# A change to a kernel

A Trainium2 kernel in raw Bass. Each change is traced through the code before it is run; then its result is given, and at the end why.

## The inputs

From the reference program:

~~~python
kernel_name = 'mk_conv_attn_hybrid_d2_conv_nchw256_r4_a270c8'
~~~

The reference program's inputs, by name, type and shape:

~~~text
x: float32 [4, 64, 16, 16]
L0_conv_ln2d_w: float32 [64]
L0_conv_ln2d_b: float32 [64]
L0_conv_inproj_w: float32 [64, 64]
L0_conv_inproj_b: float32 [64]
L0_conv_dw2d_w: float32 [64, 3, 3]
L0_conv_dw2d_b: float32 [64]
L0_conv_ssm_ln_w: float32 [64]
L0_conv_ssm_ln_b: float32 [64]
L0_conv_ssm_in_w: float32 [256, 64]
L0_conv_ssm_in_b: float32 [256]
L0_conv_ssm_dw_w: float32 [128, 3]
L0_conv_ssm_dw_b: float32 [128]
L0_conv_ssm_out_w: float32 [64, 128]
L0_conv_ssm_out_b: float32 [64]
L0_conv_outproj_w: float32 [64, 64]
L0_conv_outproj_b: float32 [64]
L1_attn_W_qkv: float32 [192, 64]
L1_attn_b_qkv: float32 [192]
L1_attn_kln_w: float32 [16, 1, 4]
L1_attn_kln_b: float32 [16, 1, 4]
L1_attn_vln_w: float32 [16, 1, 4]
L1_attn_vln_b: float32 [16, 1, 4]
L1_attn_W_proj: float32 [64, 64]
L1_attn_b_proj: float32 [64]
L1_ffn_Wg: float32 [64, 8]
L1_ffn_bg: float32 [8]
L1_ffn_W1: float32 [8, 64, 256]
L1_ffn_b1: float32 [8, 256]
L1_ffn_W2: float32 [8, 256, 64]
L1_ffn_b2: float32 [8, 64]
~~~

## The kernel

This version passes the check below. Parts that the changes do not touch are left out, as marked.

~~~python
from contextlib import ExitStack
import concourse.bass as bass
from concourse import mybir
F32 = mybir.dt.float32
F32R = mybir.dt.float32r
BF16 = mybir.dt.bfloat16
I32 = mybir.dt.int32
ALU = mybir.AluOpType
ACT = mybir.ActivationFunctionType
AX = mybir.AxisListType
LN_EPS_CONV = 1e-6
LN_EPS_TOKEN = 1e-5
STD_EPS_HEAD = 1e-5
TINY_VARIANCE = 1e-19
# ... lines 15 to 23 left out
def conv_attention_moe(nc: bass.Bass, a: dict, shapes: dict, out: bass.AP):
    B, C, H, W = shapes["x"]
    L = H * W
    P = 128
    PAIRS = B // 2
    T = L // P
    HID = shapes["L0_conv_ssm_in_w"][0] // 2
    HEADS, _, HC = shapes["L1_attn_kln_w"]
    E, _, FH = shapes["L1_ffn_W1"]
    CK = FH // P
# ... lines 34 to 36 left out
    PH = L + 2 * W
    assert 2 * C == P and HID == P and H == W and T == 2 and PAIRS == 2 and 2 * L == 512
    with ExitStack() as ctx:
        def sb(name, shape, dt=F32):
            return ctx.enter_context(nc.sbuf_tensor(name, shape, dt))
        def ps(name, shape, dt=F32):
            return ctx.enter_context(nc.psum_tensor(name, shape, dt))
        def sem(name):
            return ctx.enter_context(nc.semaphore(name))
        psT = ps("psT", [P, PAIRS, 512])
# ... lines 47 to 53 stand in the diff
        late = sb("late", [P, DW])
        x_sb = sb("x_sb", [P, PAIRS, L])
        w1_nat = sb("w1_nat", [P, E, FH])
        w2_sb = sb("w2_sb", [P, E * CK, C])
        in_raw = early[:, 0:P]
        vec = early[:, P:P + NVEC]
        sout_raw = ssm_in[:, 4, :]
# ... lines 61 to 71 left out
        warm = sb("warm", [P, 512], BF16)
        ident = sb("ident", [P, P])
# ... lines 74 to 84 left out
        kln_bL = sb("kln_bL", [P, 1])
        out_b = sb("out_b", [P, 1])
# ... lines 87 to 93 stand in the diff
        sout_w = sb("sout_w", [P, 3, P])
        sout_b = sb("sout_b", [P, 1])
        outproj_q = sb("outproj_q", [P, C])
# ... lines 97 to 99 left out
        kv_b = sb("kv_b", [P, 2 * P])
        w1_hl = sb("w1_hl", [P, E, FH], F32R)
# ... lines 102 to 111 stand in the diff
        y_sb = sb("y_sb", [P, PAIRS, L])
        gate_s = sb("gate_s", [P, PAIRS, 2, L])
# ... lines 114 to 120 left out
        x1 = sb("x1", [P, PAIRS, L])
        xa_c = sb("xa_c", [P, PAIRS, L])
# ... lines 123 to 139 left out
        t2 = sb("t2", [P, PAIRS, L])
# ... lines 141 to 165 left out
        hs = sb("hs", [P, RING, 2 * L])
        prod = sb("prod", [P, 4, L])
# ... lines 168 to 184 stand in the diff
            return ap.rearrange("p (q l) -> p q l", q=2)
        def cols(i, n=1):
            return vec[:, i:i + n]
        def hidden_bank(c):
            return (psA, psB)[c % 2][:, c // 2 % 2, :]
        def copies_bank(h):
            return (psM, psT)[h][:, h, :]
        block = ctx.enter_context(nc.Block())
        out_pairs = out.rearrange("(h q) c y x -> h (q c) (y x)", q=2)
# ... lines 194 to 204 stand in the diff
                sp.dma_start(out_pairs[h], fin[:, h, :]).then_inc(S["out_done"], 16)
            sp.wait_ge(S["out_done"], 16 * PAIRS)
        @block.gpsimd
        def _(pool):
            def identity():
                nc.gpsimd.memset(ident[:, :], 0.0).then_inc(S["ident0"], 1)
                pool.wait_ge(S["ident0"], 1)
                nc.gpsimd.affine_select(out=ident[:, :], in_=ident[:, :], compare_op=ALU.not_equal, fill=1.0, base=0,
                                        pattern=[[-1, P]], channel_multiplier=1).then_inc(S["ident_ok"], 1)
            def zero_borders():
                nc.gpsimd.memset(zpad[:, :, :, :], 0.0).then_inc(S["zeros_ok"], 1)
                nc.gpsimd.memset(u_sb[:, :, :, 0:1], 0.0).then_inc(S["zeros_ok"], 1)
                nc.gpsimd.memset(u_sb[:, :, :, PH - 1:PH], 0.0).then_inc(S["zeros_ok"], 1)
            def ones_everywhere():
                nc.gpsimd.memset(ones[:, :], 1.0).then_inc(S["ones_ok"], 1)
            def ones_in_first_row():
                nc.gpsimd.memset(first_row[:, :], 0.0).then_inc(S["row0"], 1)
                pool.wait_ge(S["row0"], 1)
                nc.gpsimd.memset(first_row[0:1, :], 1.0).then_inc(S["row_ok"], 1)
                pool.wait_ge(S["row_ok"], 1)
            def ones_beside_values():
                nc.gpsimd.memset(kv_n[:, :, :, 2 * P:2 * P + 1], 1.0).then_inc(S["ones_ok"], 1)
            def small_constants():
                nc.gpsimd.memset(minus_half[:, :], -0.5).then_inc(S["half_ok"], 1)
                nc.gpsimd.iota(rev8[:, :], pattern=[[-1, E]], base=E, channel_multiplier=0,
                               allow_small_or_imprecise_dtypes=True).then_inc(S["rev_ok"], 1)
            def mask_of_heads():
                hm = head_mask[:, :].rearrange("p (g d) -> p g d", d=HC)
                nc.gpsimd.memset(head_mask[:, :], 1.0 / L).then_inc(S["mask0"], 1)
                pool.wait_ge(S["mask0"], 1)
# ... lines 235 to 241 left out
            def gate_pickers():
# ... lines 243 to 250 left out
                for q in range(2):
                    nc.gpsimd.tensor_copy(pick_q[:, :, q, :], spread[:, :, q:q + 1].to_broadcast([6 * E, E, C]))\
                        .then_inc(S["pickq_ok"], 1)
                pool.wait_ge(S["pickq_ok"], 2)
            def identity_in_bf16():
                pool.wait_ge(S["ident_ok"], 1)
                nc.gpsimd.tensor_copy(ident_bf[:, :], ident[:, :]).then_inc(S["bf_ok"], 1)
            def ssm_out_weights():
                pool.wait_ge(S["early_in"], 16)
                pool.wait_ge(S["ssm_in"], 16)
                for tap, (fwd, bwd) in enumerate(((0, 2), (1, 1), (2, 0))):
                    for d, k in enumerate((fwd, bwd)):
                        nc.gpsimd.tensor_scalar(sout_w[:, tap, d * C:(d + 1) * C], sout_raw[:, d * C:(d + 1) * C],
                                                cols(V_SSM_DW + k), None, ALU.mult).then_inc(S["sout_w_ok"], 1)
            def wrap_columns(h):
                pool.wait_ge(S["u_ok"], h + 1)
                pool.wait_ge(S["zeros_ok"], 3)
                nc.gpsimd.tensor_copy(u_sb[:, h, :, 1:W], u_sb[:, h, :, L:L + W - 1]).then_inc(S["u_left"], 1)
                nc.gpsimd.tensor_copy(u_sb[:, h, :, L + W:L + 2 * W - 1],
                                      u_sb[:, h, :, W + 1:2 * W]).then_inc(S["u_right"], 1)
                pool.wait_ge(S["u_right"], h + 1)
            def bad_dirs(h, k):
                pool.wait_ge(S["dirs_ok"], 2 * h + k + 1)
                nc.gpsimd.tensor_scalar(dirs_bad[:, h, k, :], dirs[:, h, k, :], 0.0, 0.0, ALU.mult, ALU.add)\
                    .then_inc(S["dbad_ok"], 1)
                pool.wait_ge(S["dbad_ok"], 2 * h + k + 1)
            def bad_out(h):
                pool.wait_ge(S["o_ok"], h + 1)
                nc.gpsimd.tensor_scalar(o_bad[:, h, :], o_sb[:, h, :], 0.0, 0.0, ALU.mult, ALU.add)\
                    .then_inc(S["obad_ok"], 1)
# ... lines 281 to 297 stand in the diff
                if i % (E // 2) == 0:
                    pool.wait_ge(S["t2_ok"], h + 1)
                    nc.gpsimd.tensor_tensor(acc[:, h, 0, :], t2[:, h, :], prod[:, 0, :], ALU.add).then_inc(S["acc_ok"], 1)
                    nc.gpsimd.tensor_copy(acc[:, h, 1, :], prod[:, 1, :]).then_inc(S["acc_ok"], 1)
                else:
                    pool.wait_ge(S["acc_ok"], 2 * i)
                    nc.gpsimd.tensor_tensor(acc[:, h, :, :], acc[:, h, :, :], prod[:, 2 * i % 4:2 * i % 4 + 2, :],
                                            ALU.add).then_inc(S["acc_ok"], 2)
# ... lines 306 to 333 left out
            accumulate(6)
        @block.scalar
# ... lines 336 to 349 stand in the diff
                nc.scalar.activation(conv_diag[:, i, :], ident[:, :], ACT.Copy, scale=cols(V_CONV + PE_TAPS[i]))\
                    .then_inc(S["diag_ok"], 1)
            def in_weights():
                act.wait_ge(S["early_in"], 16)
                nc.scalar.activation(in_w[:, :], in_raw, ACT.Copy, scale=cols(V_LN0_W)).then_inc(S["in_w_ok"], 1)
            def in_bias():
# ... lines 356 to 367 stand in the diff
                nc.scalar.activation(ssm_w[:, :, :, :].rearrange("p g q o -> p (g q) o"), ssm_in[:, 0:4, :], ACT.Copy,
                                     scale=cols(V_LN1_W)).then_inc(S["ssm_w_ok"], 1)
            def ssm_biases():
                act.wait_ge(S["ssmb_ps"], 2)
                nc.scalar.activation(ssm_b[:, 0:1], psB[:, 1, 0:1], ACT.Identity, bias=cols(V_SSM_A_B))\
                             .then_inc(S["ssm_b_ok"], 1)
                nc.scalar.activation(ssm_b[:, 1:2], psB[:, 1, 1:2], ACT.Identity, bias=cols(V_SSM_G_B))\
                             .then_inc(S["ssm_b_ok"], 1)
                nc.scalar.activation(sout_b0[:, :], psB[:, 1, 2:3], ACT.Identity, bias=cols(V_SSM_OUT_B))\
# ... lines 377 to 380 left out
            def ssm_gate(h):
                act.wait_ge(S["ag_ps"], 2 * h + 1)
                act.wait_ge(S["ssm_b_ok"], 2)
                nc.scalar.activation(gate_s[:, h, :, :], per_q(psB[:, h, :]), ACT.Sigmoid, bias=ssm_b[:, 1:2])\
                    .then_inc(S["sig_ok"], 1)
            def w1_high(i):
                act.wait_ge(S["w1_in"], 16)
                nc.scalar.copy(w1_hl[:, 2 * i:2 * i + 2, :], w1_nat[:, 2 * i:2 * i + 2, :]).then_inc(S["w1h_ok"], 1)
            def gate_high():
                act.wait_ge(S["late_in"], 16)
                nc.scalar.copy(gate_hl[:, :], gate_w).then_inc(S["gateh_ok"], 1)
            def ssm_out(h, k):
                bank = (psA, psB)[k][:, h, :]
                act.wait_ge(S["dirs_ps"], 2 * h + k + 1)
                act.wait_ge(S["sout_b_ok"], 1)
                nc.scalar.activation(dirs[:, h, k, :], bank, ACT.Identity, bias=sout_b[:, 0:1],
                                     scale=1.0 / CLAMP).then_inc(S["dirs_ok"], 1)
# ... lines 398 to 410 left out
            def head_rstd(h):
                act.wait_ge(S["ss_ok"], h + 1)
                nc.scalar.activation(ss_ln[:, h, :], ss[:, h, :], ACT.Ln, scale=1.0 / (HC - 1),
                                     bias=TINY_VARIANCE).then_inc(S["ssln_ok"], 1)
# ... lines 415 to 417 left out
                nc.scalar.activation(std_ln[:, h, :], std[:, h, :], ACT.Ln, bias=STD_EPS_HEAD).then_inc(S["stdln_ok"], 1)
                act.wait_ge(S["stdln_ok"], h + 1)
                nc.scalar.activation(rinv[:, h, :], std_ln[:, h, :], ACT.Exp, scale=-1.0).then_inc(S["rinv_ok"], 1)
            def attention_weight(h):
                act.wait_ge(S["zT_ps"], 2 * h + 2)
                nc.scalar.copy(zT[:, h, :], psT[:, h, 0:P]).then_inc(S["zT_ok"], 1)
# ... lines 424 to 430 left out
            def token_high(h):
                act.wait_ge(S["xdup_ps"], h + 1)
                nc.scalar.copy(xh[:, h, :], copies_bank(h)).then_inc(S["xh_ok"], 1)
            def hidden_gelu(n):
# ... lines 435 to 437 left out
                nc.scalar.activation(hs[:, n % RING, :], hidden_bank(n), ACT.Gelu,
                                     bias=cols(V_B1 + n % (E * CK))).then_inc(S["h_ok"], 1)
            def gate_tanh(h):
                act.wait_ge(S["ld_ok"], h + 1)
                nc.scalar.activation(th[:, h, :, :], ld[:, h, :, :], ACT.Tanh, scale=0.5).then_inc(S["th_ok"], 1)
            conv_diagonal(0)
# ... lines 444 to 489 stand in the diff
            token_high(0)
            nc.scalar.preload_act_table_set("gelu_and_others")
# ... lines 492 to 529 left out
        @block.tensor
        def _(pe):
# ... lines 532 to 554 stand in the diff
                pe.wait_ge(S["early_in"], 16)
                pe.wait_ge(S["in_b_ok"], 1)
                for g in range(2):
                    m = nc.tensor.matmul(psB[:, 1, g:g + 1], ssm_in[:, 2 * g, :], cols(V_LN1_B), start=True, stop=True)
                m.then_inc(S["ssmb_ps"], 1)
                nc.tensor.matmul(psB[:, 1, 2:3], sout_raw, cols(V_SSM_DW_B), start=True, stop=True)\
                             .then_inc(S["ssmb_ps"], 1)
            def convolution(h):
                pe.wait_ge(S["z_ok"], h + 1)
                for i, tap in enumerate(PE_TAPS):
                    dy, dx = divmod(tap, 3)
                    pe.wait_ge(S["diag_ok"], i + 1)
                    m = nc.tensor.matmul(psA[:, h, 0:L].rearrange("p (y x) -> p y x", x=W), conv_diag[:, i, :],
# ... lines 568 to 574 stand in the diff
                for g, bank in ((1, psB), (0, psA)):
                    for q in range(2):
                        m = nc.tensor.matmul(bank[:, h, q * L:(q + 1) * L], ssm_w[:, g, q, :], norm_c[:, h, :],
                                             start=True, stop=True)
                    m.then_inc(S["ag_ps"], 1)
            def raster(h):
                bank = per_q(psA[:, h, :])
                pe.wait_ge(S["u_ok"], h + 1)
# ... lines 583 to 585 left out
                nc.tensor.matmul(bank[:, :, 0:L - 1], sout_w[:, 2, :], u_sb[:, h, :, W + 1:W + L], start=False,
                                 stop=True).then_inc(S["dirs_ps"], 1)
            def column(h):
                bank = per_q(psB[:, h, :])
                nc.tensor.matmul(bank, sout_w[:, 1, :], u_sb[:, h, :, W:W + L], start=True, stop=False)
                pe.wait_ge(S["u_left"], h + 1)
                nc.tensor.matmul(bank, sout_w[:, 0, :], u_sb[:, h, :, 0:L], start=False, stop=False)
                pe.wait_ge(S["u_right"], h + 1)
                nc.tensor.matmul(bank, sout_w[:, 2, :], u_sb[:, h, :, 2 * W:2 * W + L], start=False,
                                 stop=True).then_inc(S["dirs_ps"], 1)
            def outproj(h):
                pe.wait_ge(S["late_in"], 16)
                pe.wait_ge(S["outq_ok"], 1)
                nc.tensor.matmul(psM[:, h, 0:L], outproj_w, y_sb[:, h, :], start=True, stop=False)
                for k in range(2):
                    pe.wait_ge(S["dclean_ok"], 2 * h + k + 1)
                    for q in range(2):
                        m = nc.tensor.matmul(psM[q * C:(q + 1) * C, h, 0:L], outproj_q[:, :],
                                             dirs[:, h, k, q * L:(q + 1) * L], start=False, stop=(k == 1))
                m.then_inc(S["out_ps"], 1)
            def kv_bias_products(h):
                pe.wait_ge(S["kvb_ok"], 1)
                pe.wait_ge(S["row_ok"], 1)
                pe.wait_ge(S["dsign_ok"], 2 * h + 1)
# ... lines 610 to 616 stand in the diff
                                         start=False, stop=(t == T - 1))
                m.then_inc(S["kv_ps"], 1)
            def head_products(h):
                pe.wait_ge(S["kvn_ok"], h + 1)
                pe.wait_ge(S["ones_ok"], 2)
                for t in range(T):
                    nc.tensor.matmul(psA[:, h, 0:P + 1], kv_n[:, h, t, 0:P], kv_n[:, h, t, P:2 * P + 1],
# ... lines 624 to 628 left out
            def query_product(h):
                pe.wait_ge(S["heads_ok"], h + 1)
                nc.tensor.matmul(psA[:, h, P:2 * P], heads[:, h, :], q_w, start=True, stop=True)
                nc.tensor.matmul(psA[:, h, 2 * P:2 * P + 1], heads[:, h, :], cols(V_Q_B), start=True,
                                 stop=True).then_inc(S["yq_ps"], 1)
            def proj_product(h):
                pe.wait_ge(S["yq_ok"], 2 * h + 2)
                nc.tensor.matmul(psT[:, h, 0:P], yq[:, h, 0:P], proj_w, start=True, stop=True).then_inc(S["zT_ps"], 1)
                nc.tensor.matmul(psT[:, h, P:P + 1], proj_w, yq[:, h, P:P + 1], start=True,
                                 stop=True).then_inc(S["zT_ps"], 1)
            def attention(h):
                pe.wait_ge(S["zT_ok"], h + 1)
# ... lines 641 to 647 stand in the diff
                m.then_inc(S["xdup_ps"], 1)
            def logits(h):
# ... lines 650 to 652 left out
                for g in range(4):
                    for x_part in (xh, xl):
                        m = nc.tensor.matmul(psT[:, h, E * g:E * (g + 1)], x_part[:, h, g * P:(g + 1) * P], gate_hl[:, :],
                                             start=(x_part is xh), stop=(x_part is xl))
                m.then_inc(S["lg_ps"], 1)
            def hidden(n):
# ... lines 659 to 661 left out
                if n <= 1:
                    pe.wait_ge(S["yq_ok"], 2 * n + 2)
                    pe.wait_ge(S["dsign_ok"], 2 * n + 2)
# ... lines 665 to 672 left out
            def output(n):
                bank, c0 = output_slot(n)
                if n == 0:
                    pe.wait_ge(S["w2_in"], 16)
# ... lines 677 to 687 left out
            def gate_rows(h):
                pe.wait_ge(S["w3_ok"], h + 1)
                pe.wait_ge(S["bf_ok"], 1)
# ... lines 691 to 695 left out
            def spread_gates(i):
                h = i // (E // 2)
                pe.wait_ge(S["w3T_ok"], h + 1)
                pe.wait_ge(S["pickq_ok"], 2)
                if i:
                    pe.wait_ge(S["wbc_ok"], i)
                for g in range(2):
                    pick = pick_q[:, 2 * i % E + g, :, :].rearrange("r q c -> r (q c)")
                    m = nc.tensor.matmul(psT[:, h, g * L:(g + 1) * L], pick, w3T[:, h, :], start=True, stop=True)
                m.then_inc(S["wbc_ps"], 1)
            pe.wait_ge(S["warm_ok"], 1)
            keep_clock(9)
# ... lines 708 to 742 stand in the diff
            keep_clock(1)
# ... lines 744 to 752 stand in the diff
            keep_clock(1)
            head_products(1)
# ... lines 755 to 758 left out
            proj_product(1)
            hidden(1)
# ... lines 761 to 767 stand in the diff
            gate_rows(0)
            hidden(4)
# ... lines 770 to 800 left out
            spread_gates(7)
            output(14)
# ... lines 803 to 837 stand in the diff
                z = zpad[:, h, dy:dy + H, dx:dx + W]
                y = y_sb[:, h, :].rearrange("p (y x) -> p y x", x=W)
                w = cols(V_CONV + dve_taps[i])
                if i == 0:
                    dve.wait_ge(S["early_in"], 16)
                    dve.wait_ge(S["z_ok"], h + 1)
                    nc.vector.tensor_scalar(y, z, w, cols(V_CONV_B), ALU.mult, ALU.add).then_inc(Q["taps"][h], 1)
                else:
                    dve.wait_ge(Q["taps"][h], i)
                    nc.vector.scalar_tensor_tensor(out=y, in0=z, scalar=w, in1=y, op0=ALU.mult, op1=ALU.add)\
                        .then_inc(Q["taps"][h], 1)
            def conv_sum(h):
                dve.wait_ge(Q["taps"][h], len(dve_taps))
                dve.wait_ge(S["conv_ps"], h + 1)
                nc.vector.tensor_tensor(y_sb[:, h, :], psA[:, h, 0:L], y_sb[:, h, :], ALU.add).then_inc(S["y_ok"], 1)
            by_head = kvT.rearrange("p (h d) -> p h d", d=HC)
            by_head_b = kv_bias.rearrange("p (h d) -> p h d", d=HC)
            def weight_sums():
                dve.wait_ge(S["late_in"], 16)
                nc.vector.tensor_scalar(outproj_q[:, :], outproj_dup, 0.25 * CLAMP, None, ALU.mult)\
                             .then_inc(S["outq_ok"], 1)
                nc.vector.tensor_reduce(kv_gsum[:, :], by_head, AX.X, ALU.add).then_inc(S["kvg_ok"], 1)
                nc.vector.tensor_reduce(kv_bsum[:, :], by_head_b, AX.X, ALU.add).then_inc(S["kvbg_ok"], 1)
            def gated_u(h):
                dve.wait_ge(S["ag_ps"], 2 * h + 2)
                dve.wait_ge(S["ssm_b_ok"], 2)
                dve.wait_ge(S["sig_ok"], h + 1)
                nc.vector.scalar_tensor_tensor(out=u_sb[:, h, :, W:W + L], in0=per_q(psA[:, h, :]), scalar=ssm_b[:, 0:1],
                                               in1=gate_s[:, h, :, :], op0=ALU.add, op1=ALU.mult).then_inc(S["u_ok"], 1)
# ... lines 867 to 877 left out
            def ln_weights():
# ... lines 879 to 885 left out
                nc.vector.tensor_scalar(ln_kv[:, :], ln_v[:, :], cols(V_KLN_W), None, ALU.mult).then_inc(S["lnkv_ok"], 1)
                nc.vector.tensor_scalar(ln_kbv[:, :], ln_v[:, :], cols(V_KLN_B), None, ALU.mult).then_inc(S["lnkv_ok"], 1)
            def gate_low():
                dve.wait_ge(S["gateh_ok"], 1)
                nc.vector.tensor_tensor(gate_hl[C:P, :], gate_w[C:P, :], gate_hl[C:P, :].bitcast(F32),
                                        ALU.subtract).then_inc(S["gatel_ok"], 1)
            def w1_low(i):
                dve.wait_ge(S["w1h_ok"], i + 1)
                rows, experts = slice(C, P), slice(2 * i, 2 * i + 2)
                nc.vector.tensor_tensor(w1_hl[rows, experts, :], w1_nat[rows, experts, :],
                                        w1_hl[rows, experts, :].bitcast(F32), ALU.subtract).then_inc(S["w1l_ok"], 1)
            def clean_dirs(h, k):
                dve.wait_ge(S["dirs_ok"], 2 * h + k + 1)
                dve.wait_ge(S["dsign_ok"], 2 * h + k + 1)
# ... lines 900 to 906 left out
            def residual(h):
# ... lines 908 to 911 left out
                dve.wait_ge(S["olim_ok"], h + 1)
                dve.wait_ge(S["obad_ok"], h + 1)
# ... lines 914 to 920 stand in the diff
                dve.wait_ge(S["kvsq_ok"], h + 1)
                nc.vector.tensor_reduce(ss[:, h, :], kv_sq[:, h, :, :].rearrange("p t (h d) -> p (t h) d", d=HC),
                                        AX.X, ALU.add).then_inc(S["ss_ok"], 1)
            def kv_scaled(h):
                dve.wait_ge(S["rinv_ok"], h + 1)
                nc.vector.tensor_tensor(kv_n[:, h, :, 0:2 * P].rearrange("p t (h d) -> p t h d", d=HC),
                                        psA[:, h, :].rearrange("p (t h d) -> p t h d", t=T, d=HC),
                                        rinv[:, h, :].rearrange("p (t h) -> p t h", t=T).unsqueeze(3)
                                        .to_broadcast([P, T, 4 * HEADS, HC]), ALU.mult).then_inc(S["kvn_ok"], 1)
            def head_matrix(h):
# ... lines 931 to 934 left out
                nc.vector.tensor_tensor(heads1[:, h, :], psA[:, h, 0:P], ln_kv[:, :], ALU.mult).then_inc(S["h1_ok"], 1)
                nc.vector.tensor_tensor(heads3[:, h, :], psT[:, h, 0:P], ln_kbv[:, :], ALU.mult).then_inc(S["h3_ok"], 1)
                dve.wait_ge(S["ksum_ok"], h + 1)
                dve.wait_ge(S["h1_ok"], h + 1)
                nc.vector.scalar_tensor_tensor(out=heads2[:, h, :], in0=ln_vb[:, :], scalar=k_sum[:, h, :],
                                               in1=heads1[:, h, :], op0=ALU.mult, op1=ALU.add).then_inc(S["h2_ok"], 1)
# ... lines 941 to 944 left out
            def query_and_bias(h):
                dve.wait_ge(S["yq_ps"], h + 1)
                nc.vector.tensor_tensor(yq[:, h, 0:P], psA[:, h, P:2 * P], ident[:, :], ALU.add).then_inc(S["yq_ok"], 1)
                nc.vector.tensor_copy(yq[:, h, P:P + 1], psA[:, h, 2 * P:2 * P + 1]).then_inc(S["yq_ok"], 1)
# ... lines 949 to 951 left out
                nc.vector.tensor_tensor(t2[:, h, :], gelu_p[:, h, :], x1_xa[:, h, :], ALU.add).then_inc(S["t2_ok"], 1)
# ... lines 953 to 1004 left out
            def spread_out(i):
                h = i // (E // 2)
                dve.wait_ge(S["wbc_ps"], i + 1)
                nc.vector.tensor_copy(wbc[:, h, 2 * i % E:2 * i % E + 2, :], per_q(psT[:, h, :])).then_inc(S["wbc_ok"], 1)
            def gated(n):
# ... lines 1010 to 1015 left out
                nc.vector.scalar_tensor_tensor(out=prod[:, n % 4, :], in0=psM[:, bank, c0:c0 + L], scalar=cols(V_B2 + e),
                                               in1=wbc[:, h, e, :], op0=ALU.add, op1=ALU.mult).then_inc(S["prod_ok"], 1)
# ... lines 1018 to 1021 left out
            def first_pair_sum():
                dve.wait_ge(S["acc_ok"], E)
                nc.vector.tensor_tensor(fin[:, 0, :], acc[:, 0, 0, :], acc[:, 0, 1, :], ALU.add).then_inc(S["fin_ok"], 1)
            def last_experts():
# ... lines 1026 to 1028 left out
                nc.vector.tensor_tensor(part_sum[:, 0, :], acc[:, 1, 0, :], acc[:, 1, 1, :], ALU.add)\
# ... lines 1030 to 1032 left out
                nc.vector.tensor_tensor(part_sum[:, 1, :], part_sum[:, 0, :], prod[:, 2, :], ALU.add)\
                             .then_inc(S["psum_ok"], 1)
                gated(15)
# ... lines 1036 to 1086 stand in the diff
            query_and_bias(1)
            largest(0)
            second(0)
# ... lines 1090 to 1098 stand in the diff
            gated_pair(1)
            largest(1)
# ... lines 1101 to 1178 left out
~~~

## The check

Each version is built for the chip and then run in the instruction-level simulator with its race detector on. The run must end, and the outputs must be finite and agree with the reference within bounds. A version can fail by a data race, a semaphore race, a deadlock, NaN or inf, wrong values, a read of memory that it has not written, or a refusal by the build. The simulator fills memory that was never written with NaN and refuses most reads of bytes that still belong to an earlier tile.

## Change 1, to the kernel above

~~~diff
--- before.py
+++ after.py
@@ -47,7 +47,6 @@
         psM = ps("psM", [P, PAIRS, 512])
         psA = ps("psA", [P, PAIRS, 512])
         psB = ps("psB", [P, PAIRS, 512])
-        x_tok = sb("x_tok", [P, PAIRS, T, P])
         early = sb("early", [P, P + NVEC])
         ssm_in = sb("ssm_in", [P, 5, P])
         DW = 9 * P + C + 2 * E
@@ -87,7 +86,10 @@
         sout_b0 = sb("sout_b0", [P, 1])
         minus_half = sb("minus_half", [P, 4])
         rev8 = sb("rev8", [P, E])
+        center = sb("center", [P, P])
+        mean_of = sb("mean_of", [P, P])
         in_w = sb("in_w", [P, P])
+        z_w = sb("z_w", [P, P])
         in_b = sb("in_b", [P, 1])
         ssm_w = sb("ssm_w", [P, 2, 2, P])
         ssm_b = sb("ssm_b", [P, 2])
@@ -102,10 +104,12 @@
         gate_hl = sb("gate_hl", [P, E], F32R)
         st = sb("st", [P, PAIRS, 4, 6])
         mv = sb("mv", [P, PAIRS, 4, 2])
-        lnv = sb("lnv", [P, PAIRS, 4])
-        rstd = sb("rstd", [P, PAIRS, 4])
+        cen_sq = sb("cen_sq", [P, PAIRS, L])
+        lnv = sb("lnv", [P, PAIRS, L])
+        rstd = sb("rstd", [P, PAIRS, L])
+        z_n = sb("z_n", [P, PAIRS, L])
+        rstd4 = sb("rstd4", [P, PAIRS, 4])
         var_eps = sb("var_eps", [P, PAIRS, 4])
-        norm_t = sb("norm_t", [P, PAIRS, T, P])
         norm_d = sb("norm_d", [P, PAIRS, 2 * T, 2, C])
         norm_c = sb("norm_c", [P, PAIRS, L])
         zpad = sb("zpad", [P, PAIRS, H + 2, PADW])
@@ -168,17 +172,17 @@
         acc = sb("acc", [P, PAIRS, 2, L])
         part_sum = sb("part_sum", [P, 2, L])
         fin = sb("fin", [P, PAIRS, L])
-        names = """early_in ssm_in late_in xp_in w1_in w2_in
-            warm_ok ident0 ident_ok bf_ok zeros_ok pick0 pick_ok pickq_ok mask0 mask1 mask_ok ones_ok row0 row_ok rev_ok half_ok
+        names = """early_in ssm_in late_in w1_in w2_in
+            warm_ok mean_ok center_ok zw_ps z_w_ok ident0 ident_ok bf_ok zeros_ok pick0 pick_ok pickq_ok mask0 mask1 mask_ok ones_ok row0 row_ok rev_ok half_ok
             in_w_ok inb_ps in_b_ok diag_ok ssm_w_ok ssmb_ps ssm_b_ok sout_w_ok sout_b0_ok sout_b_ok
             out_b_ok outq_ok kvg_ok kvw_ok kvbg_ok kvb_ok lnv_ok lnkv_ok w1h_ok w1l_ok gateh_ok gatel_ok
             wbc_ps wbc_ok h_ps h_ok e_ps prod_ok acc_ok psum_ok fin_ok out_done""".split()
-        once_per_pair = """vare_ok z_ps z_ok conv_ps y_ok ag_ps sig_ok u_ok u_left u_right dirs_ps dirs_ok dsign_ok
+        once_per_pair = """vare_ok zn_ok z_ps z_ok conv_ps y_ok ag_ps sig_ok u_ok u_left u_right dirs_ps dirs_ok dsign_ok
             dbad_ok dlim_ok dclean_ok out_ps o_ok osign_ok obad_ok olim_ok oclean_ok x1_ok x1xa_ok kv_ps
             kvsq_ok ss_ok ssln_ok std_ok stdln_ok rinv_ok kvn_ok heads_ps ksum_ok h1_ok h2_ok h3_ok heads_ok yq_ps
             yq_ok zT_ps zT_ok zb_ok p_ps gelu_ok t2_ok xdup_ps xh_ok xl_ok lg_ps m12_ok ld_ok th_ok w3_ok w3T_ps
             w3T_ok""".split()
-        pair_names = "xt_in tT_ps t_stats t_mv t_lnv t_rstd t_norm cT_ps c_norm taps gate_chain".split()
+        pair_names = "x_in cen_ps sq_ok var_ps t_lnv t_rstd c_norm t2T_ps t2_stats t2_mv t2_rstd t2_norm taps gate_chain".split()
         S = {n: sem(n) for n in names + once_per_pair}
         Q = {n: [sem(f"{n}_{h}") for h in range(PAIRS)] for n in pair_names}
         def per_q(ap):
@@ -194,11 +198,10 @@
         @block.sync
         def _(sp):
             for h in range(PAIRS):
-                sp.dma_start(x_tok[:, h, :, :], a["x_tok"][:, h]).then_inc(Q["xt_in"][h], 16)
+                sp.dma_start(x_sb[:, h, :], a["x_chan"][:, h]).then_inc(Q["x_in"][h], 16)
             sp.dma_start(ssm_in[:, :, :], a["ssm"]).then_inc(S["ssm_in"], 16)
             sp.dma_start(late[:, :], a["late"]).then_inc(S["late_in"], 16)
             sp.dma_start(w1_nat[:, :, :], a["w1"]).then_inc(S["w1_in"], 16)
-            sp.dma_start(x_sb[:, :, :], a["x_chan"]).then_inc(S["xp_in"], 16)
             sp.dma_start(w2_sb[:, :, :], a["w2"]).then_inc(S["w2_in"], 16)
             for h in range(PAIRS):
                 sp.wait_ge(S["fin_ok"], h + 1)
@@ -281,17 +284,17 @@
                 pool.wait_ge(S["obad_ok"], h + 1)
             def attention_residual(h):
                 pool.wait_ge(S["x1_ok"], h + 1)
-                pool.wait_ge(Q["c_norm"][h], 3)
+                pool.wait_ge(Q["c_norm"][h], 2)
                 nc.gpsimd.tensor_tensor(x1_xa[:, h, :], x1[:, h, :], xa_c[:, h, :], ALU.add).then_inc(S["x1xa_ok"], 1)
                 pool.wait_ge(S["x1xa_ok"], h + 1)
             def token_rsqrt(h):
-                pool.wait_ge(Q["t_mv"][h], 4)
+                pool.wait_ge(Q["t2_mv"][h], 1)
                 pool.wait_ge(S["half_ok"], 1)
                 nc.gpsimd.tensor_scalar(var_eps[:, h, :], mv[:, h, :, 1], LN_EPS_TOKEN, None, ALU.add)\
                     .then_inc(S["vare_ok"], 1)
                 pool.wait_ge(S["vare_ok"], h + 1)
-                nc.gpsimd.tensor_tensor(rstd[:, h, :], var_eps[:, h, :], minus_half[:, :], ALU.pow)\
-                    .then_inc(Q["t_rstd"][h], 1)
+                nc.gpsimd.tensor_tensor(rstd4[:, h, :], var_eps[:, h, :], minus_half[:, :], ALU.pow)\
+                    .then_inc(Q["t2_rstd"][h], 1)
             def accumulate(i):
                 h = i // (E // 2)
                 pool.wait_ge(S["prod_ok"], 2 * i + 2)
@@ -336,14 +339,14 @@
         def _(act):
             act.dma_start(early[:, :], a["early"]).then_inc(S["early_in"], 16)
             nc.scalar.preload_act_table_set("natural_log_exp_and_others")
+            def center_squares(n, h):
+                act.wait_ge(Q["cen_ps"][h], n + 1)
+                nc.scalar.activation(cen_sq[:, h, :], psT[:, h, 0:L], ACT.Square).then_inc(Q["sq_ok"][h], 1)
             def rsqrt(n, h, eps):
-                act.wait_ge(Q["t_mv"][h], n + 1)
-                nc.scalar.activation(lnv[:, h, :], mv[:, h, :, 1], ACT.Ln, bias=eps).then_inc(Q["t_lnv"][h], 1)
+                act.wait_ge(Q["var_ps"][h], n + 1)
+                nc.scalar.activation(lnv[:, h, :], psT[:, h, L:2 * L], ACT.Ln, bias=eps).then_inc(Q["t_lnv"][h], 1)
                 act.wait_ge(Q["t_lnv"][h], n + 1)
                 nc.scalar.activation(rstd[:, h, :], lnv[:, h, :], ACT.Exp, scale=-0.5).then_inc(Q["t_rstd"][h], 1)
-            def norm_out(n, h, dst):
-                act.wait_ge(Q["cT_ps"][h], n + 1)
-                nc.scalar.copy(dst[:, h, :], psM[:, h, L:2 * L]).then_inc(Q["c_norm"][h], 1)
             def conv_diagonal(i):
                 act.wait_ge(S["early_in"], 16)
                 act.wait_ge(S["ident_ok"], 1)
@@ -356,12 +359,9 @@
                 act.wait_ge(S["inb_ps"], 1)
                 nc.scalar.activation(in_b[:, :], psB[:, 1, 3:4], ACT.Identity, bias=cols(V_IN_B))\
                              .then_inc(S["in_b_ok"], 1)
-            def in_out(h):
-                act.wait_ge(S["z_ps"], h + 1)
-                act.wait_ge(S["zeros_ok"], 1)
-                act.wait_ge(S["in_b_ok"], 1)
-                nc.scalar.activation(zpad[:, h, 1:H + 1, 1:W + 1], psM[:, h, 0:L].rearrange("p (y x) -> p y x", x=W),
-                                     ACT.Identity, bias=in_b[:, 0:1]).then_inc(S["z_ok"], 1)
+            def z_weights():
+                act.wait_ge(S["zw_ps"], 1)
+                nc.scalar.copy(z_w[:, :], psB[:, 1, P:2 * P]).then_inc(S["z_w_ok"], 1)
             def ssm_weights():
                 act.wait_ge(S["ssm_in"], 16)
                 act.wait_ge(S["early_in"], 16)
@@ -444,46 +444,45 @@
             in_weights()
             in_bias()
             conv_diagonal(1)
+            center_squares(0, 0)
             rsqrt(0, 0, LN_EPS_CONV)
+            center_squares(0, 1)
             rsqrt(0, 1, LN_EPS_CONV)
             conv_diagonal(2)
             conv_diagonal(3)
-            norm_out(0, 0, norm_c)
-            in_out(0)
+            z_weights()
             conv_diagonal(4)
-            norm_out(0, 1, norm_c)
             ssm_weights()
-            in_out(1)
             ssm_biases()
+            center_squares(1, 0)
             rsqrt(1, 0, LN_EPS_CONV)
             gate_high()
-            norm_out(1, 0, norm_c)
             nc.scalar.preload_act_table_set("sigmoid_and_others")
             ssm_gate(0)
             nc.scalar.preload_act_table_set("natural_log_exp_and_others")
             w1_high(0)
+            center_squares(1, 1)
             rsqrt(1, 1, LN_EPS_CONV)
             nc.scalar.preload_act_table_set("sigmoid_and_others")
-            norm_out(1, 1, norm_c)
             ssm_out(0, 0)
             ssm_out(0, 1)
             ssm_gate(1)
             w1_high(1)
             conv_out(0)
             nc.scalar.preload_act_table_set("natural_log_exp_and_others")
+            center_squares(2, 0)
             rsqrt(2, 0, LN_EPS_TOKEN)
             ssm_out(1, 0)
             ssm_out(1, 1)
-            norm_out(2, 0, xa_c)
             w1_high(2)
             squares(0)
             conv_out(1)
             head_rstd(0)
+            center_squares(2, 1)
             rsqrt(2, 1, LN_EPS_TOKEN)
             nc.scalar.preload_act_table_set("gelu_and_others")
             attention_weight(0)
             proj_gelu(0)
-            norm_out(2, 1, xa_c)
             nc.scalar.preload_act_table_set("natural_log_exp_and_others")
             squares(1)
             head_rstd(1)
@@ -532,23 +531,38 @@
             def keep_clock(n):
                 for _ in range(n):
                     nc.tensor.matmul(psB[:, 0, :], warm[:, 0:P], warm[:, :], start=True, stop=True)
-            def to_tokens(h, src, ready):
-                pe.wait_ge(S[ready], h + 1)
+            def centered(n, h, src):
+                pe.wait_ge(S["center_ok"], 1)
+                if n == 0:
+                    pe.wait_ge(Q["x_in"][h], 16)
+                elif n == 1:
+                    pe.wait_ge(S["y_ok"], h + 1)
+                else:
+                    pe.wait_ge(S["x1_ok"], h + 1)
+                nc.tensor.matmul(psT[:, h, 0:L], center[:, :], src[:, h, :], start=True, stop=True)\
+                             .then_inc(Q["cen_ps"][h], 1)
+            def variance(n, h):
+                pe.wait_ge(Q["sq_ok"][h], n + 1)
+                pe.wait_ge(S["mean_ok"], 4)
+                nc.tensor.matmul(psT[:, h, L:2 * L], mean_of[:, :], cen_sq[:, h, :], start=True, stop=True)\
+                             .then_inc(Q["var_ps"][h], 1)
+            def t2_to_tokens(h):
+                pe.wait_ge(S["t2_ok"], h + 1)
                 for t in range(T):
-                    m = nc.tensor.transpose(psT[:, h, t * P:(t + 1) * P], src[:, h, t * P:(t + 1) * P], ident[:, :])
-                m.then_inc(Q["tT_ps"][h], 1)
-            def to_channels(n, h):
-                for t in range(T):
-                    pe.wait_ge(Q["t_norm"][h], T * n + t + 1)
-                    m = nc.tensor.transpose(psM[:, h, L + t * P:L + (t + 1) * P], norm_t[:, h, t, :], ident[:, :])
-                m.then_inc(Q["cT_ps"][h], 1)
+                    m = nc.tensor.transpose(psT[:, h, t * P:(t + 1) * P], t2[:, h, t * P:(t + 1) * P], ident[:, :])
+                m.then_inc(Q["t2T_ps"][h], 1)
+            def z_weight_product():
+                pe.wait_ge(S["in_w_ok"], 1)
+                pe.wait_ge(S["center_ok"], 1)
+                nc.tensor.matmul(psB[:, 1, P:2 * P], center[:, :], in_w[:, :], start=True, stop=True)\
+                             .then_inc(S["zw_ps"], 1)
             def in_bias_product():
                 pe.wait_ge(S["early_in"], 16)
                 nc.tensor.matmul(psB[:, 1, 3:4], in_raw, cols(V_LN0_B), start=True, stop=True).then_inc(S["inb_ps"], 1)
             def in_product(h):
-                pe.wait_ge(Q["c_norm"][h], 1)
-                pe.wait_ge(S["in_w_ok"], 1)
-                nc.tensor.matmul(psM[:, h, 0:L], in_w[:, :], norm_c[:, h, :], start=True, stop=True)\
+                pe.wait_ge(Q["x_in"][h], 16)
+                pe.wait_ge(S["z_w_ok"], 1)
+                nc.tensor.matmul(psM[:, h, 0:L], z_w[:, :], x_sb[:, h, :], start=True, stop=True)\
                              .then_inc(S["z_ps"], 1)
             def ssm_bias_products():
                 pe.wait_ge(S["ssm_in"], 16)
@@ -568,7 +582,7 @@
                                          zpad[:, h, dy:dy + H, dx:dx + W], start=(i == 0), stop=(i == len(PE_TAPS) - 1))
                 m.then_inc(S["conv_ps"], 1)
             def ssm_products(h):
-                pe.wait_ge(Q["c_norm"][h], 2)
+                pe.wait_ge(Q["c_norm"][h], 1)
                 pe.wait_ge(S["ssm_w_ok"], 1)
                 pe.wait_ge(S["ssm_b_ok"], 2)
                 pe.wait_ge(S["sout_b0_ok"], 1)
@@ -610,7 +624,7 @@
                 nc.tensor.matmul(psA[:, h, :].rearrange("p (t n) -> p t n", t=T), first_row[:, :],
                                  kv_b[:, :].unsqueeze(1).to_broadcast([P, T, 2 * P]), start=True, stop=False)
             def keys_values(h):
-                pe.wait_ge(Q["c_norm"][h], 3)
+                pe.wait_ge(Q["c_norm"][h], 2)
                 pe.wait_ge(S["kvw_ok"], 1)
                 for t in range(T):
                     m = nc.tensor.matmul(psA[:, h, t * 2 * P:(t + 1) * 2 * P], xa_c[:, h, t * P:(t + 1) * P], kv_w[:, :],
@@ -641,7 +655,7 @@
                 nc.tensor.matmul(psM[:, h, 0:L], zT[:, h, :], xa_c[:, h, :], start=True, stop=True).then_inc(S["p_ps"], 1)
             def token_copies(h):
                 for t in range(T):
-                    pe.wait_ge(Q["t_norm"][h], T * 3 + (t + 1 if h == 0 else T))
+                    pe.wait_ge(Q["t2_norm"][h], t + 1 if h == 0 else T)
                     for q in range(2):
                         src = norm_d[:, h, q * T + t, :, :].rearrange("p a c -> p (a c)")
                         m = nc.tensor.transpose(copies_bank(h)[:, (q * T + t) * P:(q * T + t + 1) * P], src, ident[:, :])
@@ -708,35 +722,38 @@
             in_bias_product()
             keep_clock(6)
             pe.wait_ge(S["ident_ok"], 1)
-            to_channels(0, 0)
+            centered(0, 0, x_sb)
+            z_weight_product()
+            variance(0, 0)
             ssm_bias_products()
             in_product(0)
-            to_channels(0, 1)
+            centered(0, 1, x_sb)
+            variance(0, 1)
             convolution(0)
             in_product(1)
-            to_tokens(0, y_sb, "y_ok")
+            centered(1, 0, y_sb)
             convolution(1)
-            to_channels(1, 0)
+            variance(1, 0)
             keep_clock(2)
             ssm_products(0)
-            to_tokens(1, y_sb, "y_ok")
+            centered(1, 1, y_sb)
             raster(0)
-            to_channels(1, 1)
+            variance(1, 1)
             column(0)
             ssm_products(1)
             outproj(0)
             keep_clock(1)
             raster(1)
-            to_tokens(0, x1, "x1_ok")
+            centered(2, 0, x1)
             column(1)
-            to_channels(2, 0)
+            variance(2, 0)
             kv_bias_products(0)
             keep_clock(2)
             keys_values(0)
             outproj(1)
             kv_bias_products(1)
             keep_clock(6)
-            to_tokens(1, x1, "x1_ok")
+            centered(2, 1, x1)
             head_products(0)
             keep_clock(6)
             query_product(0)
@@ -744,9 +761,9 @@
             proj_product(0)
             keep_clock(1)
             attention(0)
-            to_channels(2, 1)
+            variance(2, 1)
             keep_clock(2)
-            to_tokens(0, t2, "t2_ok")
+            t2_to_tokens(0)
             keys_values(1)
             keep_clock(8)
             token_copies(0)
@@ -761,7 +778,7 @@
             attention(1)
             hidden(2)
             hidden(3)
-            to_tokens(1, t2, "t2_ok")
+            t2_to_tokens(1)
             output(1)
             output(2)
             output(3)
@@ -803,35 +820,48 @@
             output(15)
         @block.vector
         def _(dve):
-            def stats(n, h):
-                if n:
-                    dve.wait_ge(Q["tT_ps"][h], n)
-                    dve.wait_ge(Q["t_norm"][h], T * n)
-                else:
-                    dve.wait_ge(Q["xt_in"][h], 16)
+            def warm_tile():
+                nc.vector.memset(warm[:, :], 1.0).then_inc(S["warm_ok"], 1)
+            def z_out(h):
+                dve.wait_ge(S["z_ps"], h + 1)
+                dve.wait_ge(Q["t_rstd"][h], 1)
+                nc.vector.tensor_tensor(z_n[:, h, :], psM[:, h, 0:L], rstd[:, h, :], ALU.mult).then_inc(S["zn_ok"], 1)
+                dve.wait_ge(S["zn_ok"], h + 1)
+                dve.wait_ge(S["zeros_ok"], 1)
+                dve.wait_ge(S["in_b_ok"], 1)
+                nc.vector.tensor_scalar(zpad[:, h, 1:H + 1, 1:W + 1], z_n[:, h, :].rearrange("p (y x) -> p y x", x=W),
+                                        in_b[:, 0:1], None, ALU.add).then_inc(S["z_ok"], 1)
+            def normalise(n, h, dst):
+                dve.wait_ge(Q["t_rstd"][h], n + 1)
+                nc.vector.tensor_tensor(dst[:, h, :], psT[:, h, 0:L], rstd[:, h, :], ALU.mult)\
+                             .then_inc(Q["c_norm"][h], 1)
+            def centering():
+                dve.wait_ge(S["ident_ok"], 1)
+                dve.wait_ge(S["mean_ok"], 4)
+                nc.vector.tensor_tensor(center[:, :], ident[:, :], mean_of[:, :], ALU.subtract).then_inc(S["center_ok"], 1)
+            def mean_blocks():
+                for q in range(2):
+                    for r in range(2):
+                        nc.vector.memset(mean_of[q * C:(q + 1) * C, r * C:(r + 1) * C], 1.0 / C if q == r else 0.0)\
+                            .then_inc(S["mean_ok"], 1)
+            def stats(h):
+                dve.wait_ge(Q["t2T_ps"][h], 1)
                 for g in range(4):
-                    src = psT[:, h, g * C:(g + 1) * C] if n else x_tok[:, h, g // 2, g % 2 * C:(g % 2 + 1) * C]
-                    m = nc.vector.bn_stats(st[:, h, g, :], src)
-                m.then_inc(Q["t_stats"][h], 1)
-                dve.wait_ge(Q["t_stats"][h], n + 1)
+                    m = nc.vector.bn_stats(st[:, h, g, :], psT[:, h, g * C:(g + 1) * C])
+                m.then_inc(Q["t2_stats"][h], 1)
+                dve.wait_ge(Q["t2_stats"][h], 1)
                 for g in range(4):
                     m = nc.vector.bn_aggr(mv[:, h, g, :], st[:, h, g, :])
-                m.then_inc(Q["t_mv"][h], 1)
-            def normalise(n, h):
-                dve.wait_ge(Q["t_rstd"][h], n + 1)
-                if n:
-                    dve.wait_ge(Q["cT_ps"][h], n)
+                m.then_inc(Q["t2_mv"][h], 1)
+            def normalised_copies(h):
+                dve.wait_ge(Q["t2_rstd"][h], 1)
                 for g in range(4):
                     t, q = divmod(g, 2)
-                    src = psT[:, h, g * C:(g + 1) * C] if n else x_tok[:, h, t, q * C:(q + 1) * C]
-                    if n == 3:
-                        dst = norm_d[:, h, q * T + t, :, :]
-                        src = src.unsqueeze(1).to_broadcast([P, 2, C])
-                    else:
-                        dst = norm_t[:, h, t, q * C:(q + 1) * C]
-                    m = nc.vector.tensor_scalar(dst, src, mv[:, h, g, 0:1], rstd[:, h, g:g + 1], ALU.subtract, ALU.mult)
+                    src = psT[:, h, g * C:(g + 1) * C].unsqueeze(1).to_broadcast([P, 2, C])
+                    m = nc.vector.tensor_scalar(norm_d[:, h, q * T + t, :, :], src, mv[:, h, g, 0:1],
+                                                rstd4[:, h, g:g + 1], ALU.subtract, ALU.mult)
                     if q == 1:
-                        m.then_inc(Q["t_norm"][h], 1)
+                        m.then_inc(Q["t2_norm"][h], 1)
             dve_taps = [tap for tap in range(9) if tap not in PE_TAPS]
             def conv_tap(i, h):
                 dy, dx = divmod(dve_taps[i], 3)
@@ -914,7 +944,7 @@
                 nc.vector.copy_predicated(o_sb[:, h, :], o_bad[:, h, :].bitcast(I32), o_sign[:, h, :])\
                     .then_inc(S["oclean_ok"], 1)
                 dve.wait_ge(S["oclean_ok"], h + 1)
-                dve.wait_ge(S["xp_in"], 16)
+                dve.wait_ge(Q["x_in"][h], 16)
                 nc.vector.scalar_tensor_tensor(out=x1[:, h, :], in0=o_sb[:, h, :], scalar=CLAMP, in1=x_sb[:, h, :],
                                                op0=ALU.mult, op1=ALU.add).then_inc(S["x1_ok"], 1)
             def square_sums(h):
@@ -1036,51 +1066,47 @@
                 dve.wait_ge(S["psum_ok"], 2)
                 dve.wait_ge(S["prod_ok"], 16)
                 nc.vector.tensor_tensor(fin[:, 1, :], part_sum[:, 1, :], prod[:, 3, :], ALU.add).then_inc(S["fin_ok"], 1)
-            nc.vector.memset(warm[:, :], 1.0).then_inc(S["warm_ok"], 1)
-            stats(0, 0)
-            stats(0, 1)
-            normalise(0, 0)
-            normalise(0, 1)
+            warm_tile()
+            mean_blocks()
+            centering()
+            z_out(0)
+            z_out(1)
             weight_sums()
             conv_tap(0, 0)
             conv_tap(1, 0)
             conv_tap(2, 0)
             conv_tap(3, 0)
             conv_sum(0)
-            stats(1, 0)
             conv_tap(0, 1)
-            normalise(1, 0)
+            normalise(1, 0, norm_c)
             conv_tap(1, 1)
             conv_tap(2, 1)
             ln_weights()
             conv_tap(3, 1)
             conv_sum(1)
             gated_u(0)
-            stats(1, 1)
-            normalise(1, 1)
+            normalise(1, 1, norm_c)
             kv_weights()
             w1_low(0)
             clean_dirs(0, 0)
             clean_dirs(0, 1)
             gated_u(1)
             residual(0)
-            stats(2, 0)
-            normalise(2, 0)
+            normalise(2, 0, xa_c)
             w1_low(1)
             clean_dirs(1, 0)
             clean_dirs(1, 1)
             square_sums(0)
             residual(1)
             kv_scaled(0)
-            stats(2, 1)
             head_matrix(0)
             query_and_bias(0)
             gate_low()
-            normalise(2, 1)
+            normalise(2, 1, xa_c)
             tokens_after_attention(0)
-            stats(3, 0)
+            stats(0)
             square_sums(1)
-            normalise(3, 0)
+            normalised_copies(0)
             kv_scaled(1)
             token_low(0)
             head_matrix(1)
@@ -1090,9 +1116,9 @@
             tokens_after_attention(1)
             gate_parts(0)
             w1_low(2)
-            stats(3, 1)
+            stats(1)
             rows_out(0)
-            normalise(3, 1)
+            normalised_copies(1)
             w1_low(3)
             gated_pair(0)
             token_low(1)
~~~

### Trace

1. Hunks, in order.
- Buffers: x_tok and norm_t go. `center`, `mean_of`, `z_w`, `cen_sq`, `z_n`, `rstd4` come, and `lnv`/`rstd` widen to [P,2,256].
- Semaphores: `mean_ok center_ok zw_ps z_w_ok zn_ok` come, with per-pair `x_in cen_ps sq_ok var_ps t2_*`; `xp_in`, `xt_in`, `tT_ps`, `t_stats`, `t_mv`, `t_norm`, `cT_ps` go.
- Sync: x_sb is loaded per pair, on `x_in[h]`.
- Pool: the `c_norm` threshold drops 3→2; `token_rsqrt` uses `t2_mv` and `rstd4`.
- ACT: `center_squares` and `z_weights` come, `norm_out` and `in_out` go, and `rsqrt` reads psT cols 256:512.
- PE: `centered`, `variance`, `z_weight_product` (psB bank 1, cols 128:256), and `in_product` now uses z_w and x_sb.
- DVE: `z_out`, `mean_blocks`, `centering`, a new `normalise`, and separate t2 code.
- The call lists of ACT, PE and DVE are reordered.

2. Space. Per partition, x_tok and norm_t free 2 KiB each. The additions are three 512 B matrices, cen_sq and z_n at 2 KiB each, and about 4 KiB for the wider lnv and rstd. Growth is about 5.5 KiB; the old total cannot be formed from the printed lines.

3. First writers. mean_of is written by four memsets of 64 partitions × 64 columns, which cover [128,128], and `mean_ok` reaches 4. `centering` waits `mean_ok` 4 and `ident_ok` 1 before writing center. PE `centered` waits `center_ok`. x_sb is read after `x_in[h]` 16. z_w is read after `z_w_ok`. cen_sq is read after `sq_ok`. Every new read follows a write of the same name.

4. Arithmetic. center = I − blockdiag(1/64) is symmetric, so `center.T @ x` subtracts the mean of each image's 64 channels. mean_of applied to the squares gives the variance, spread over all 64 rows. z_w = center·in_w, so `z_w.T @ x` = in_w.T·(center·x); multiplying by rstd, which is equal over an image's 64 channels, needs in_w to be block diagonal per image. The lines that build in_raw are left out, so that structure rests on the input packing.

5. psT reuse. Could `centered(1, 0)` overwrite psT while ACT still reads it? It waits `y_ok` 1, which follows `z_out(0)`, which waits `t_rstd[0]` 1, which follows the Ln that read cols 256:512. `centered(2, h)` waits `x1_ok`, which descends from `ssm_products(h)` waiting `c_norm[h]` 1, set by `normalise(1, h)`. Those reuses are ordered.

6. psB bank 1. ACT `in_bias` reads col 3 after `inb_ps`. `z_weight_product` writes cols 128:256 of the same bank after `in_w_ok` and `center_ok`; neither wait covers `in_b_ok`, because `in_weights` comes before `in_bias` on ACT. The Trainium skill's PSUM page says two engines on the same bank and quadrant collide even at different columns. PE has `keep_clock(6)`, the `ident_ok` wait and `centered(0, 0)` between in_bias_product and this matmul, so the accesses are probably apart in time, but no semaphore orders them. This is a possible race of B's kind on disjoint bytes.

7. Run PE and ACT from the start of the new lists.
- PE: `centered(0, 0, x_sb)` raises `cen_ps[0]` to 1; `z_weight_product()` raises `zw_ps` to 1; `variance(0, 0)` waits `sq_ok[0]` 1.
- ACT: after `in_weights`, `in_bias`, `conv_diagonal(1)`, `center_squares(0, 0)` sees `cen_ps[0]` 1 and sets `sq_ok[0]` 1.
- PE: variance sets `var_ps[0]` 1; `ssm_bias_products` waits `ssm_in`, `early_in` and `in_b_ok`, all met.
- ACT: `rsqrt(0, 0, LN_EPS_CONV)` passes, setting `t_rstd[0]` to 1.
- ACT next: `center_squares(0, 1)`, which executes `act.wait_ge(Q["cen_ps"][h], n + 1)`, so `cen_ps[1]` must be 1.
- PE next: `in_product(0)`, which executes `pe.wait_ge(S["z_w_ok"], 1)`.

8. Who meets those two waits? `z_w_ok` is raised only in `z_weights()`, on ACT; the ACT list puts it after `center_squares(0, 1)`, `rsqrt(0, 1, ...)`, `conv_diagonal(2)` and `conv_diagonal(3)`. `cen_ps[1]` is raised only by `centered(n, 1, ...)` on PE, first by `centered(0, 1, x_sb)`, which follows `in_product(0)`. ACT holds at `cen_ps[1]` = 0 and PE holds at `z_w_ok` = 0. Each needs an instruction standing behind the other's wait.

9. Could either queue go around the wait? The Trainium skill's TensorE page says MATMULs stay in program order, with only LDWEIGHTS pulled ahead, and that ACT's queue is strict FIFO. Raw Bass has no scheduler here to reorder the calls. Both call lists are printed without gaps over this stretch, so the cycle closes.

10. DVE meanwhile stops in `z_out(0)` at `z_ps` 1, which `in_product(0)` would have raised. No other engine raises either missing count.

11. A second, later cycle has the same form. ACT puts `rsqrt(2, 1, LN_EPS_TOKEN)` before `attention_weight(0)`, and it needs `var_ps[1]` 3. PE puts `variance(2, 1)` after `attention(0)`, which waits `zT_ok` 1 from `attention_weight(0)`. Previously `rsqrt(2, 1)` depended on DVE's `t_mv`, and only the later `norm_out(2, 1)` depended on PE's product in that place.

12. Remaining places. In the t2 path `t2T_ps` 1 → bn_stats → `t2_mv` 1 → Pool → `t2_rstd` 1 → `normalised_copies`, raising `t2_norm` to 2, agrees with `token_copies`. The `c_norm` thresholds 1 and 2 match two `normalise` calls per pair.

13. Forecast. The bank overlap of step 6 lies early, but its occurrence depends on timing and on whether disjoint columns of a bank count as a conflict. The cycle of steps 7 and 8 is certain on every schedule and stops PE and ACT at the first normalisation. The run is expected to hang.

Verdict before the run: it deadlocks (chance of passing: 2 in 100).

### Result

The version failed with a data race.

~~~text
PsumBankConflict: PSUM bank conflict (core 0): Activation READ(psB) and the earlier PE WRITE(psB) both use PSUM bank 7, partitions 0-31, and nothing orders them: the earlier instruction is PE instruction #18 and engine Activation is only synchronized with PE instructions through #10.
Prior Instruction I-450 :  PE Matmult wait:S[center_ok]>=1 out=[dt.float32@psB_set+640:[[1024, 128], [1, 128]]] in=[dt.float32@in_w_set:[[128, 128], [1, 128]], dt.float32@center_set:[[128, 128], [1, 128]]] start_tensor_calc=True stop_tensor_calc=True tile_size=(128, 128) tile_position=(0, 0)  update:S[zw_ps]++1
Current Instruction I-192 : ACT Activation wait:S[inb_ps]>=1 out=[dt.float32@in_b_set:[[1, 128], [1, 1]]] in=[dt.float32@psB_set+515:[[1024, 128], [1, 1]], dt.float32@early_set+130:[[179, 128], [1, 1]], 1, 0] func=ActivationFunctionType.Identity  update:S[in_b_ok]++1
~~~

## Trying a fix

Step 6 found this: PE I-450 writes psB+640 (`zw_ps`) while ACT I-192 reads psB+515, unordered in bank 7. `z_weight_product` must wait `in_b_ok`; `ssm_bias_products` must likewise wait `z_w_ok`. Call order must also open the cycles of steps 8 and 11.

~~~diff
--- before.py
+++ after.py
@@ -447,9 +447,9 @@
             center_squares(0, 0)
             rsqrt(0, 0, LN_EPS_CONV)
+            z_weights()
             center_squares(0, 1)
             rsqrt(0, 1, LN_EPS_CONV)
             conv_diagonal(2)
             conv_diagonal(3)
-            z_weights()
             conv_diagonal(4)
             ssm_weights()
@@ -554,4 +554,5 @@
             def z_weight_product():
                 pe.wait_ge(S["in_w_ok"], 1)
+                pe.wait_ge(S["in_b_ok"], 1)
                 pe.wait_ge(S["center_ok"], 1)
                 nc.tensor.matmul(psB[:, 1, P:2 * P], center[:, :], in_w[:, :], start=True, stop=True)\
@@ -569,4 +570,5 @@
                 pe.wait_ge(S["early_in"], 16)
                 pe.wait_ge(S["in_b_ok"], 1)
+                pe.wait_ge(S["z_w_ok"], 1)
                 for g in range(2):
                     m = nc.tensor.matmul(psB[:, 1, g:g + 1], ssm_in[:, 2 * g, :], cols(V_LN1_B), start=True, stop=True)
@@ -756,4 +758,5 @@
             centered(2, 1, x1)
             head_products(0)
+            variance(2, 1)
             keep_clock(6)
             query_product(0)
@@ -762,5 +765,4 @@
             keep_clock(1)
             attention(0)
-            variance(2, 1)
             keep_clock(2)
             t2_to_tokens(0)
~~~

Both psB reads on ACT now precede the next PE write of that bank. `z_weights()` needs only `zw_ps`, raised before `variance(0, 0)`, so the new `z_w_ok` wait closes no cycle. `variance(2, 1)` needs `center_squares(2, 1)`, which stands before `attention_weight(0)`. Space and counts are unchanged by the patch. The remaining risk is in left-out lines, such as the packing of `in_raw` or the Pool call order; a pass is likely. Chance of passing: 84 in 100.

The patched version passed the check.

The run confirms the patch as a whole, though not on a chip; no hunk was tested alone. It cures the fault: the `in_b_ok` and `z_w_ok` waits order both ACT reads of psB bank 1 before the next PE write there, and both cycles are open. On ACT `z_weights()` also stands behind `rsqrt(0, 0, LN_EPS_CONV)`; its `var_ps[0]` is raised by `variance(0, 0)`, ahead of `ssm_bias_products`, so the `z_w_ok` wait still closes no cycle. For the second cycle, ACT's `rsqrt(2, 1, LN_EPS_TOKEN)` could perhaps move instead behind `proj_gelu(0)` and the table preload after it; that was not run, and it rests on left-out lines of `proj_gelu`.

## Why change 1 failed

The rule is the one that step 6 takes from the PSUM page: accesses of two engines to one bank and quadrant must be ordered, even at disjoint columns. Before the change the next PE write of this bank was in `ssm_bias_products`, behind its `in_b_ok` wait. On a chip an overlap raises `PSUM_COLLISION` and may corrupt the read; whether these two overlap in time was not measured. The mutual wait would hang a chip anyway.

The trace in hindsight. Step 6 found the exact pair, noted that "no semaphore orders them", then called it "probably apart in time" and "a possible race". Step 13 ranked it below the hang because "its occurrence depends on timing". That was the error: the check objects to missing order, and disjoint columns were already covered by the skill page cited. Both accesses come before the blocked waits: `in_bias()` precedes `center_squares(0, 1)` on ACT, and `z_weight_product()` precedes `in_product(0)` on PE. So the unordered pair is reached before the hang.

Step 6 also stopped one pair short: `ssm_bias_products` writes the bank from which `z_weights()` reads, with no wait on `z_w_ok`. Steps 7 to 9 and 11 hold by the printed lists, though the failing run ended before showing a hang.

To carry over. When a new matmul writes a PSUM bank and quadrant that another engine also reads or writes, look for a wait that orders the two, ignoring columns and likely timing, and do the same for the new product's own reader and the next write. If a hang is also certain, check whether both accesses stand ahead of the blocked waits in their queues.
